# A change to a kernel

A Trainium2 kernel in Tile. Each change is traced through the code before it is run; then its result is given, and at the end why.

## The inputs

From the reference program:

~~~python
kernel_name = 'mk_macaron_d4_jaxref_r8_8adc66'
~~~

The reference program's inputs, by name, type and shape:

~~~text
L0_attn_x: float32 [4, 512, 128]
L0_attn_w_qkv: float32 [384, 128]
L0_attn_w_out: float32 [128, 128]
L0_attn_rel_emb: float32 [129, 8]
L0_ffn_input_patterns: float32 [1024, 128]
L0_ffn_process_input_weights: float32 [512, 1024]
L0_ffn_process_values: float32 [512, 64]
L0_ffn_output_input_weights: float32 [1024, 64]
L0_ffn_output_patterns: float32 [1024, 128]
L1_attn_Wq: float32 [128, 128]
L1_attn_Wk: float32 [128, 128]
L1_attn_Wv: float32 [128, 128]
L1_attn_Wo: float32 [128, 128]
L1_attn_Wb: float32 [128, 16]
L1_attn_bb: float32 [16]
L1_ffn_in_proj_w: float32 [384, 128]
L1_ffn_in_proj_b: float32 [384]
L1_ffn_out_proj_w: float32 [128, 128]
L1_ffn_out_proj_b: float32 [128]
L1_ffn_gate_w: float32 [8, 128]
L1_ffn_gate_b: float32 [8]
L1_ffn_expert_w: float32 [8, 128, 128]
L1_ffn_expert_b: float32 [8, 128]
L1_ffn_ln1_w: float32 [128]
L1_ffn_ln1_b: float32 [128]
L1_ffn_ln2_w: float32 [128]
L1_ffn_ln2_b: float32 [128]
L2_attn_Wqkv: float32 [384, 128]
L2_attn_Wout: float32 [128, 128]
L2_ffn_router_w: float32 [128, 8]
L2_ffn_router_b: float32 [8]
L2_ffn_w1: float32 [8, 128, 1024]
L2_ffn_b1: float32 [8, 1024]
L2_ffn_w2: float32 [8, 512, 128]
L2_ffn_b2: float32 [8, 128]
L3_attn_Wq: float32 [128, 128]
L3_attn_bq: float32 [128]
L3_attn_Wk: float32 [128, 128]
L3_attn_bk: float32 [128]
L3_attn_Wv: float32 [128, 128]
L3_attn_bv: float32 [128]
L3_attn_Wo: float32 [128, 128]
L3_attn_bo: float32 [128]
L3_ffn_wqkv: float32 [2, 128, 1536]
L3_ffn_q_scale: float32 [2, 64]
L3_ffn_k_scale: float32 [2, 64]
L3_ffn_wo: float32 [2, 512, 128]
L3_ffn_ln_g: float32 [2, 128]
L3_ffn_ln_b: float32 [2, 128]
L3_ffn_w1: float32 [2, 128, 682]
L3_ffn_b1: float32 [2, 682]
L3_ffn_w2: float32 [2, 341, 128]
L3_ffn_b2: float32 [2, 128]
~~~

## The kernel

This version passes the check below. Parts that the changes do not touch are left out, as marked.

~~~python
import math
from collections import deque
from contextlib import contextmanager
import numpy as np
import concourse.bass as bass
import concourse.tile as tile
from concourse import mybir
from concourse._compat import with_exitstack
from concourse.bass import ts
from concourse.masks import make_identity
F32, I32 = mybir.dt.float32, mybir.dt.int32
AF = mybir.ActivationFunctionType
ALU = mybir.AluOpType
AX = mybir.AxisListType
P = 128
B, S, D, H, HD = 4, 512, 128, 16, 8
NT = B * S // P
# ... lines 18 to 29 left out
        self.at, self.n = {}, 0
# ... lines 31 to 79 left out
def tile_macaron(ctx, tc, x_in, const_in, vec_in, w0_in, ws_in, ws3_in, w2f_in, w3_in, out):
# ... lines 81 to 134 left out
    def inverse_root(sb, dst, src, name, op, c, eng=None):
# ... lines 136 to 141 left out
        for to, a, b in ((yy, -0.703952253, 1.681913895), (dst, -0.50000016, 1.50000048)):
            eng.tensor_mul(t, yy, yy)
            if eng is nc.vector:
                eng.scalar_tensor_tensor(t, t, a, xx, ALU.mult, ALU.mult)
                eng.scalar_tensor_tensor(to, t, b, yy, ALU.add, ALU.mult)
            else:
                eng.tensor_mul(t, t, xx)
                eng.tensor_scalar(t, t, a, b, ALU.mult, ALU.add)
                eng.tensor_mul(to, t, yy)
# ... lines 151 to 166 left out
    ordered = {"act": False}
    def by_order(i):
        if ordered["act"]:
            tc.keep_in_program_order(i)
    def scaled_by_act(dst, src, b, stats):
# ... lines 172 to 175 left out
        for i in range(TB):
            t = b * TB + i
            by_order(nc.scalar.activation(dst[:, t, :], src[:, t, :], AF.Identity, scale=r[:, i : i + 1], bias=m[:, i : i + 1]))
    def normalize(dst, src, b, pinned=False):
        scaled(dst, src, b, statistics(src, b, None, pinned))
    def turn(b):
        pt = bank("m", "pt_y")
        for t in range(TB):
            transpose_in_order(pt[:, ts(t, P)], y[:, b * TB + t, :])
        by_order(nc.scalar.copy(yT[:, b, :], pt))
# ... lines 186 to 195 left out
    def tick(busy=False):
        clock[0] += 1
        for c in list(chains):
            while c[2] and clock[0] >= c[1] + c[2][0][0] and not (busy and c[2][0][2]):
                busy |= c[2][0][2]
                run(c)
    def leave_normed(b, spare, gap):
        st = []
        spare(1, lambda: st.append(statistics(x, b)), False)
# ... lines 205 to 207 left out
        spare(1, scale, False)
        spare(gap, lambda: turn(b))
        if routed:
            spare(1, lambda: logits(b))
# ... lines 212 to 245 left out
    def l0_ffn(tag):
        with pool(tag) as sb:
# ... lines 248 to 278 left out
            def largest(row, vals, r):
# ... lines 280 to 288 left out
                for i in range(7):
                    halves = [t.rearrange("p (n i k) -> p n i k", i=2, k=64 >> i) for t in (two[i % 2], two[1 - i % 2])]
                    for to, op in enumerate((ALU.max, ALU.min)):
                        nc.vector.tensor_tensor(halves[1][:, :, to, :], halves[0][:, :, 0, :], halves[0][:, :, 1, :], op)
# ... lines 293 to 301 left out
                above, equal = (sb.tile([P, 8, B], F32, tag=n, name=n) for n in ("above", "equal"))
# ... lines 303 to 333 left out
            pq = sb.tile([P, 512], F32, name="pq4")
            nc.vector.tensor_copy(pq[:, 0:256], p4[:, 0:256])
            nc.vector.tensor_copy(pq[:, 256:512], p4[:, 256:512])
            pp = bank("m", "pp")
            mm(pp[:B, :], selb.rearrange("p (b n) -> p b n", n=P)[:, :, 0], pq)
# ... lines 339 to 366 left out
            po = bank("m", "po0")
            for q in range(4):
                mm(po[ts(q, 32), :256], agg, oiw[:64, ts(q, 256)])
            nc.scalar.activation(oa, po[:, :256], AF.Gelu)
            largest(oa, by_neuron(oa, "out"), kept[1])
            po = bank("m", "po1")
            op = W0(w0, "op").rearrange("p (c n) -> p c n", n=D)
            for c in range(8):
                mm(po[ts(c % 4, 32), :D], kept[1][:, c, :], op[:, c, :], c < 4, c >= 4)
            o4 = sb.tile([P, D], F32, name="o4")
            nc.vector.tensor_copy(o4, po[:, :D])
# ... lines 378 to 396 left out
    def l0_attn(l0_tiles):
        pin = tc.keep_in_program_order
        with pool("l0a") as sb:
# ... lines 400 to 414 left out
            def repeated(b):
                twice[b] = sb.tile([P, 16, P], F32, tag="twice", name="twice")
                a = yT[:, b, 0:1]
                for n, to in (([[0, 4], [1, 32]], twice[b][:, 0, :]), ([[32, 15], [0, 2], [1, 64]], twice[b][:, 1:, :])):
                    src = bass.AP(a.tensor, a.offset, [list(a.ap[0])] + n)
                    if len(n) == 2:
                        to = to.rearrange("p (r k) -> p r k", k=32)
                    else:
                        to = to.rearrange("p n (r k) -> p n r k", k=64)
                    pin(nc.scalar.copy(to, src))
            def queries(b):
                pq = bank("m", "pq")
                mm_in_order(pq, wqkv[:, 0:128], yT[:, b, :])
                qT[b] = sb.tile([P, S], F32, tag="qT", name="qT", bufs=2)
                pin(nc.scalar.copy(qT[b], pq))
            def relative(n):
# ... lines 431 to 436 left out
                else:
                    pin(nc.scalar.copy(qe, pe3))
# ... lines 439 to 450 left out
            def keys(b):
                pk = bank("m", "pk")
                mm_in_order(pk, wqkv[:, 128:256], yT[:, b, :])
                for j in range(4):
                    to, mj = kms[b % 2][:, j, 32:], kmask[:, j : j + 1]
                    if j % 2:
                        pin(nc.scalar.activation(to, pk, AF.Copy, scale=mj))
                    else:
                        pin(nc.vector.tensor_scalar_mul(to, pk, mj))
            def values(b, n4):
# ... lines 461 to 463 left out
                to = v2s[b % 2][:, ts(n4, 4), :, :].rearrange("p n g c -> p (n g) c")
                src = pv.rearrange("p (n g d) -> p n g d", g=2, d=HD)
                if n4 % 2:
                    for h in range(2):
                        pin(nc.scalar.copy(to[64 * h : 64 * h + 64, :, VW * h : VW * h + HD], src[64 * h : 64 * h + 64, :, h, :]))
                else:
                    a = const("pm2")
                    mask = bass.AP(a.tensor, a.offset, [list(a.ap[0]), [0, 32], [HD, 2], [1, HD]])
                    pin(nc.vector.tensor_mul(to.rearrange("p n (g c) -> p n g c", c=VW)[:, :, :, :HD], src, mask))
# ... lines 473 to 499 left out
            def turn_weights(n):
                s = steps[n].rearrange("p (a h) k -> p a (h k)", h=2)
                PT = sb.tile([P, 8, P], F32, tag="PT", name="PT", bufs=2)
                for half in range(2):
# ... lines 504 to 506 left out
                    pin(nc.scalar.copy(PT[:, ts(half, 4), :].rearrange("p a b -> p (a b)"), pt))
                steps[n] = PT
            def with_values(n):
                b, t = n // TB, n % TB
                PT = steps.pop(n)
                po = bank("m", "po_l0")
                for hp in range(8):
                    for c in range(4):
                        mm_in_order(
                            po[32 * c : 32 * c + 32, ts(hp, 2 * VW)], PT[:, hp, ts(c, 32)], v2s[b % 2][:, t * 4 + c, hp, :]
                        )
                o = po[:, : H * VW].rearrange("p (h c) -> p h c", c=VW)
# ... lines 519 to 523 left out
            def turn_sums(b):
# ... lines 525 to 528 left out
                pin(nc.scalar.copy(aoT[b], pt))
            def output(b):
                po = bank("m", "po")
                for t in range(TB):
                    mm_in_order(po[:, ts(t, D)], aoT[b][:, ts(t, P)], wo)
                xb = x[:, ts(b, TB), :].rearrange("p t d -> p (t d)")
                pin(nc.vector.tensor_add(xb, po, xb))
# ... lines 536 to 545 left out
            for n in range(-9, NT + 4):
                for place, (part, lag) in enumerate(stages):
# ... lines 548 to 553 left out
                    if n >= 0 or place == 0:
                        tick()
# ... lines 556 to 558 left out
    def marked_keys(sb, src, bias):
        km = sb.tile([P, 4, S], F32, tag="km", name="km", bufs=2)
        for j in range(4):
            mj, bj = kmask[:, j : j + 1], bias[:, j : j + 1]
            if j % 2:
                by_order(nc.scalar.activation(km[:, j, :], src, AF.Identity, scale=mj, bias=bj))
# ... lines 565 to 586 left out
    def dense_attention(sb, prepare, finish, wo, masked, tiles=None):
        vhs, nms = tiles or attention_tiles(sb)
        ordered["act"] = True
# ... lines 590 to 597 left out
        def maxima(step, half):
# ... lines 599 to 601 left out
            pq = bank("q", "pq_at")
            for i in range(2):
                g = half * 2 + i
                mm_in_order(
                    pq[:, i * 512 : i * 512 + nk],
# ... lines 607 to 609 left out
            if not masked:
                a = nm[:, qt, 0:1]
                to = bass.AP(a.tensor, a.offset + 64 * half + HD * (j ^ 1), [list(a.ap[0]), [32, 2]])
                nc.vector.tensor_reduce(to, pq.rearrange("p (i n) -> p i n", i=2), AX.X, ALU.max)
                return
            for i in range(2):
                at = 64 * half + 32 * i + HD * (j ^ 1)
                s = sb.tile([P, S], F32, tag="s", name="s")
                nc.vector.tensor_tensor_reduce(
                    s[:, :nk], pq[:, i * 512 : i * 512 + nk], causal[:, S - nk :], 1.0, -BIG, ALU.add, ALU.max,
# ... lines 620 to 640 left out
        def weights(step, half, pk):
            q0 = step % TB * P if masked else 0
            PT = sb.tile([P, 2, S], F32, tag="PT", name="PT", bufs=4)
            by_order(nc.scalar.activation(PT[:, :, q0:], pk[:, :, q0:], AF.Exp, scale=SC8))
# ... lines 645 to 664 left out
        def end(u):
            b, j = units[u]
            ao, oT = seqs[b]["ao"], oTs.pop(u)
            pt = bank("m", "pt_at")
            for qt in range(TB):
                transpose_in_order(pt[:, ts(qt, P)], oT[:, ts(qt, P)])
# ... lines 671 to 676 left out
        def output(b):
# ... lines 678 to 680 left out
            aoT = sb.tile([P, S], F32, tag="oT", name="aoT")
            by_order(nc.scalar.copy(aoT, pt))
            seqs[b]["aoT"] = aoT
        def project(b):
            po = bank("m", "po_ao")
            for t in range(TB):
                mm_in_order(po[:, ts(t, D)], seqs[b]["aoT"][:, ts(t, P)], wo)
            finish(b, po.rearrange("p (t d) -> p t d", d=D))
            del seqs[b]
        oTs = {}
        for u, (b, j) in enumerate(units):
# ... lines 692 to 697 left out
            if j == 0:
                for at, f in prepare(b, seq(b)["vh"], seq(b)):
                    if b or at >= -LEAD:
                        later.setdefault((n + math.floor(at), int(at % 1 * 2)), []).append(f)
                    else:
# ... lines 703 to 705 left out
                        else:
                            tick()
        for n in range(-LEAD, n_steps + 5):
            for half in range(2):
# ... lines 710 to 718 left out
                if 1 <= n <= n_steps:
                    with_values(n - 1, half)
                    if half and n % TB == 0:
                        u = n // TB - 1
                        oTs[u] = sb.tile([P, S], F32, tag="oT", name="oT")
                        by_order(nc.scalar.copy(oTs[u], pos.pop(u)))
                fs = later.pop((n, half), ())
                tick(bool(fs))
# ... lines 727 to 729 left out
        ordered["act"] = False
    def l1_ffn(tag, xb, l1_tiles):
        with pool(tag) as sb, banks(tag + "ps", **MIX):
# ... lines 733 to 735 left out
            def prepare(b, vh, seq):
# ... lines 737 to 756 left out
                def queries():
                    pq = bank("m", "pq1")
                    mm_in_order(pq, WS(ws, "1f_wq"), seq["in"])
                    seq["q"] = sb.tile([P, S], F32, tag="qT", name="qT", bufs=2)
                    by_order(nc.scalar.activation(seq["q"], pq, AF.Identity, bias=bq))
                def keys():
# ... lines 763 to 765 left out
                    by_order(nc.scalar.copy(kT, pk))
# ... lines 767 to 776 left out
    def l1_experts(sb, b):
# ... lines 778 to 787 left out
        def gates():
            pl = bank("m", "pl")
            for t in range(TB):
                mm_in_order(pl[:, ts(t, 8)], yT[:, b, ts(t, P)], WS(ws, "gate"))
            g = st["g"] = sb.tile([P, TB, 8], F32, tag="g", name="g", bufs=2)
            r = st["r"] = sb.tile([P, TB], F32, tag="s8", name="s8", bufs=2)
            nc.vector.tensor_add(g, pl[:, : TB * 8].rearrange("p (t e) -> p t e", e=8), rows(VEC(vec, "gate_b"), TB))
            nc.vector.tensor_reduce(r, g, AX.X, ALU.max)
            nc.vector.tensor_sub(g, g, bcast(r, 8))
            by_order(nc.scalar.activation(g, g, AF.Exp))
        def choice():
            g, r = st["g"], st["r"]
            nc.vector.tensor_reduce(r, g, AX.X, ALU.add)
            nc.vector.reciprocal(r, r)
            nc.vector.tensor_mul(g, g, bcast(r, 8))
            oh1 = first_max(sb, g, "oh1")
            g2 = sb.tile([P, TB, 8], F32, tag="g2", name="g2")
            nc.vector.scalar_tensor_tensor(g2, oh1, -4.0, g, ALU.mult, ALU.add)
            oh2 = first_max(sb, g2, "oh2")
            nc.vector.tensor_add(oh1, oh1, oh2)
            nc.vector.tensor_mul(g, g, oh1)
        def turn_gates():
            pt = bank("m", "pt_g")
            for t in range(TB):
                transpose_in_order(pt[:8, ts(t, P)], st["g"][:, t, :])
            st["gT"] = sb.tile([8, S], F32, tag="gT", name="gT")
            by_order(nc.scalar.copy(st["gT"], pt[:8, :]))
        def biases():
            pb = bank("m", "pb")
            for t in range(TB):
                mm_in_order(pb[:, ts(t, D)], st["gT"][:, ts(t, P)], eb[:8, :])
            nc.vector.tensor_add(yb, yb, pb.rearrange("p (t d) -> p t d", d=D))
        def products(t):
            if "e" in psum["bufs"]:
                pe = [bank("e", "pe1") for _ in range(2)]
            else:
                p = bank("q" if "q" in psum["bufs"] else "d", "pe1")
                pe = [p[:, 0:512], p[:, 512:1024]]
            for half in range(2):
                mm_in_order(pe[half], yT[:, b, ts(t, P)], ew[:, ts(half, 512)])
            st["pe", t] = pe
        def sum_up(pe, t, n):
            yt = y[:, b * TB + t, :]
            for e in range(n):
                nc.vector.scalar_tensor_tensor(yt, pe[e // 4][:, ts(e % 4, D)], st["g"][:, t, e : e + 1], yt, ALU.mult, ALU.add)
        def experts(t):
            sum_up(st.pop(("pe", t)), t, 8)
        def shared_experts(t):
            pe = st.pop(("pe", t))
            tmp = sb.tile([P, 4, D], F32, tag="by_act", name="by_act", bufs=2)
            for e in range(4):
                nc.scalar.activation(tmp[:, e, :], pe[1][:, ts(e, D)], AF.Identity, scale=st["g"][:, t, 4 + e : 5 + e])
            sum_up(pe, t, 4)
            po = bank("m", "pe_sum")
            for e in range(4):
                mm_in_order(po[:, :D], ident, tmp[:, e, :], e == 0, e == 3)
            yt = y[:, b * TB + t, :]
            nc.vector.tensor_add(yt, yt, po[:, :D])
        def both(t):
            products(t)
            experts(t)
        def residual():
            eng.tensor_add(xb, xb, yb)
        spare = chain(b)
        spare(2, statistics_of_y, False)
        spare(4, lambda: affine(1), False)
        spare(4, lambda: turn(b))
        alone = b == B - 1 and routed
        if alone:
            spare(1, lambda: products(0))
        spare(2, gates)
        spare(2, choice, False)
        if alone:
            spare(1, lambda: products(1))
        spare(3, turn_gates)
        spare(2, biases)
        if alone:
            spare(1, lambda: products(2))
        for t in range(TB):
            if alone:
                spare(1, lambda t=t: shared_experts(t), False)
                if t == 0:
                    spare(1, lambda: products(3))
            else:
                spare(2, lambda t=t: both(t))
        spare(1, statistics_of_y, False)
        spare(4, lambda: affine(2), False)
        spare(2, residual, False)
        leave_normed(b, spare, 2)
    def linear_tiles(sb):
        vms = []
        for i in range(2):
            vms.append(sb.tile([P, TB, 4, D], F32, name=f"vm{i}"))
            nc.gpsimd.memset(vms[i], 0.0)
        return vms
    def l1_attn(vms):
# ... lines 884 to 889 stand in the diff
                    begin_sequence(b)
                    seqs[b] = {
                        "qkv": sb.tile([P, TB, 400], F32, tag="qkv", name="qkv", bufs=2),
                        "sq": sb.tile([P, TB, 256], F32, tag="sq", name="sq"),
                    }
# ... lines 895 to 902 stand in the diff
                qkv, vm = seqs[b]["qkv"], vms[b % 2]
                rn = sb.tile([P, TB * 32], F32, tag="rn", name="rn")
                nc.vector.tensor_reduce(rn, seqs[b].pop("sq").rearrange("p t (h d) -> p (t h) d", d=HD), AX.X, ALU.add)
# ... lines 906 to 912 stand in the diff
                for t in range(TB):
                    a = vm[:, t, 0, 0:1]
                    to = bass.AP(a.tensor, a.offset, [list(a.ap[0]), [32, 4], [D + HD, 4], [1, HD]])
                    nc.vector.tensor_mul(
                        to, qkv[:, t, 256:384].rearrange("p (g j d) -> p g j d", g=4, j=4),
                        beta[:, t, :].rearrange("p (g j) -> p g j", g=4)[:, :, :, None].to_broadcast([P, 4, 4, HD]),
                    )
            def to_features(n):
                b, t = n // TB, n % TB
                qkv = seqs[b]["qkv"]
                pt = bank("m", "pt_1a")
# ... lines 924 to 930 stand in the diff
            def scores(n):
                qkT, qm = steps[n]["qkT"], steps[n].pop("qm")
                PT = sb.tile([P, H, P], F32, tag="PT", name="PT", bufs=2)
                for half in range(2):
                    pss = bank("d", "ps_1a")
                    for i in range(2):
                        g = 2 * half + i
                        mm_in_order(
                            pss[:, ts(i, 512)], qkT[32 * g : 32 * g + 32, 1, :],
                            qm[32 * g : 32 * g + 32].rearrange("p j l -> p (j l)"),
# ... lines 941 to 947 stand in the diff
                    else:
                        nc.vector.tensor_mul(to, pss.rearrange("p (h l) -> p h l", l=P), rows(const("m1"), 8))
                steps[n]["PT"] = PT
            def with_values(n):
                b, t = n // TB, n % TB
                vm, st = vms[b % 2], steps[n]
                po = bank("m", "po_1a")
                if t:
                    mm_in_order(po[:, :P], seqs[b]["state"], st["qkT"][:, 0, :], True, False)
                for j in range(4):
                    for g in range(4):
                        mm_in_order(
                            po[32 * g : 32 * g + 32, :P], vm[:, t, j, 32 * g : 32 * g + 32], st["PT"][:, 4 * g + j, :],
                            t == 0 and j == 0, j == 3,
                        )
                if t < TB - 1:
                    pst = bank("o", "pst")
                    a = vm[:, t, 0, 0:1]
                    v = bass.AP(a.tensor, a.offset, [list(a.ap[0]), [32, 4], [D + HD, 4], [1, HD]])
                    mm_in_order(pst[:, :D], seqs[b]["qkv"][:, t, 128:256], v)
                    new = sb.tile([P, P], F32, tag="state", name="state", bufs=2)
                    nc.vector.tensor_mul(new, pst[:, :D], const("bd8"))
                    if t:
# ... lines 971 to 977 stand in the diff
                pz = bank("m", "pz_1a")
                mm_in_order(pz[:, :D], steps.pop(n)["oT"], wo)
                xt = x[:, b * TB + t, :]
                nc.vector.tensor_add(xt, pz[:, :D], xt)
                if t == TB - 1:
                    leave_normed(b, chain(b), 3)
                    del seqs[b]
            for n in range(-6, NT + 3):
                for part, lag in ((project, -6), (to_features, -1), (scores, 0), (with_values, 1), (output, 2)):
# ... lines 987 to 993 stand in the diff
        nc.sync.dma_start(yd.rearrange("(p t) d -> p t d", t=NT)[:, ts(b, TB), :], y[:, ts(b, TB), :])
        pl = bank("m", "pl2")
        for t in range(TB):
            mm_in_order(pl[:, ts(t, 8)], yT[:, b, ts(t, P)], WS(ws, "2f_rw"))
        nc.vector.tensor_add(
            routed["g"][:, ts(b, TB), :], pl[:, : TB * 8].rearrange("p (t e) -> p t e", e=8), rows(VEC(vec, "2f_rb"), TB)
        )
    def l2_ffn(tag):
        ready.clear()
        with pool(tag) as sb, banks(tag + "ps", a=2, g=2, t=2, m=2):
            l2_slots(sb)
    def l2_slots(sb):
        od = dram.tile([P * SLOTS, D], F32, tag="od", name="od")
        g = routed.pop("g")
        softmax8(sb, g)
        oh = first_max(sb, g, "oh")
        cum = [sb.tile([P, NT, 8], F32, name=f"cum{i}") for i in range(2)]
        src = oh
        for i in range(4):
            n, dst = 1 << i, cum[i % 2]
            nc.vector.tensor_copy(dst[:, :n, :], src[:, :n, :])
            nc.vector.tensor_add(dst[:, n:, :], src[:, n:, :], src[:, : NT - n, :])
            src = dst
        before = sb.tile([P, NT, 8], F32, name="before")
        nc.vector.tensor_sub(before, src, oh)
        pos = bank("m", "pos")
        flat = lambda v: v.rearrange("p t e -> p (t e)")
        mm(pos[:, 128:136], ones, src[:, NT - 1, :])
        mm(pos[:, 0:128], ones, flat(before), True, False)
        mm(pos[:, 0:128], const("m1"), flat(oh), False, True)
        ni = sb.tile([P, 8], I32, name="ni")
        nf, base, end = (sb.tile([P, 8], F32, name=n) for n in ("nf", "base", "end"))
        nc.vector.tensor_scalar_add(ni, pos[:, 128:136], float(P - 1))
        nc.vector.tensor_scalar(ni, ni, 7, None, ALU.arith_shift_right)
        nc.vector.tensor_copy(nf, ni)
        tri = sb.tile([P, 8, 8], F32, name="tri")
        nc.vector.tensor_mul(tri, rows(nf, 8), const("lower8").rearrange("p (e i) -> p e i", i=8))
        nc.vector.tensor_reduce(base, tri, AX.X, ALU.add)
        nc.vector.tensor_add(end, base, nf)
        past = sb.tile([P, SLOTS, 8], F32, name="past")
        nc.vector.tensor_tensor(past, bcast(const("iota")[:, :SLOTS], 8), rows(end, SLOTS), ALU.is_ge)
        es = sb.tile([P, SLOTS], F32, name="es")
        nc.vector.tensor_reduce(es, past, AX.X, ALU.add)
        ei = sb.tile([P, SLOTS], I32, name="ei")
        nc.vector.tensor_scalar_min(ei, es, 7.0)
        to = sb.tile([P, NT, 8], F32, name="to")
        nc.vector.scalar_tensor_tensor(to, rows(base, NT), float(P), pos[:, 0:128].rearrange("p (t e) -> p t e", e=8), ALU.mult, ALU.add)
        nc.vector.tensor_mul(to, to, oh)
        at, di, qi = (sb.tile([P, NT], I32, name=n) for n in ("at", "di", "qi"))
        df, slot, place = (sb.tile([P, NT], F32, name=n) for n in ("df", "slot", "place"))
        nc.vector.tensor_reduce(df, to, AX.X, ALU.add)
        nc.vector.tensor_scalar_add(at, df, -1.0)
        nc.vector.tensor_scalar(qi, at, 7, None, ALU.arith_shift_right)
        nc.vector.tensor_scalar(di, at, P - 1, None, ALU.bitwise_and)
        nc.vector.tensor_copy(slot, qi)
        nc.vector.tensor_copy(place, di)
        in_place = sb.tile([P, NT, P], F32, name="in_place")
        in_slot = sb.tile([P, NT, SLOTS], F32, name="in_slot")
        nc.vector.tensor_tensor(in_slot, rows(const("iota")[:, :SLOTS], NT), bcast(slot, SLOTS), ALU.is_equal)
        nc.vector.tensor_mul(in_slot, in_slot, bcast(const("row1"), SLOTS))
        pi = bank("m", "pi")
        for t in range(NT):
            nc.vector.tensor_scalar(in_place[:, t, :], const("iota"), place[:, t : t + 1], None, ALU.is_equal)
            mm(pi[:, :SLOTS], in_place[:, t, :], in_slot[:, t, :], t == 0, t == NT - 1)
        come = sb.tile([P, SLOTS], I32, name="come")
        nc.vector.tensor_scalar(come, pi[:, :SLOTS], -1.0, 0.0, ALU.add, ALU.max)
        w, xT, hT, out_rows = {}, {}, {}, {}
        def load(s):
            e = nc.values_load(ei[0:1, s : s + 1], engines=[mybir.EngineType.SP], min_val=0, max_val=7)
            w[s] = sb.tile([P, W2F.n], F32, tag="w", name="w", bufs=5)
            nc.sync.dma_start(w[s], w2f_in[bass.ds(e, 1), :, :].rearrange("e p n -> (e p) n"))
        def fetch(s):
            xg = sb.tile([P, D], F32, tag="xg", name="xg", bufs=4)
            nc.gpsimd.indirect_dma_start(xg, None, yd[:, :], bass.IndirectOffsetOnAxis(ap=come[:, s : s + 1], axis=0))
            xT[s] = xg
        def to_features(s):
            pt = bank("t", "pt_x")
            transpose_in_order(pt[:, :P], xT[s])
            xT[s] = sb.tile([P, P], F32, tag="xT", name="xT", bufs=3)
            nc.scalar.copy(xT[s], pt[:, :P])
        def hidden(s):
# ... lines 1075 to 1080 left out
            for c in range(4):
                sg = sb.tile([P, P], F32, tag="sg", name="sg", bufs=4)
                nc.scalar.activation(sg, pg[:, ts(c, P)], AF.Sigmoid, bias=b1[:, 4 + c : 5 + c])
                nc.vector.scalar_tensor_tensor(hT[s][:, c, :], pa[:, ts(c, P)], b1[:, c : c + 1], sg, ALU.add, ALU.mult)
            del xT[s]
        def result(s):
            po = bank("m", "po2")
            w2 = W2F(w[s], "w2")
            for c in range(4):
                mm_in_order(po[:, :D], hT[s][:, c, :], w2[:, ts(c, D)], c == 0, c == 3)
            o = sb.tile([P, D], F32, tag="o", name="o", bufs=4)
            nc.vector.tensor_add(o, po[:, :D], W2F(w[s], "b2"))
# ... lines 1093 to 1100 left out
        for b in range(B):
# ... lines 1102 to 1106 left out
            spare = chain(b)
            spare(0, update, False)
            leave_normed(b, spare, 2)
# ... lines 1110 to 1117 left out
    def l2_attn(v4s):
        pin = tc.keep_in_program_order
        with pool("l2a") as sb:
# ... lines 1121 to 1129 left out
            def repeated(b):
                four[b] = sb.tile([P, 16, 4, 32], F32, tag="four", name="four")
                a = yT[:, b, 0:1]
                pin(nc.scalar.copy(four[b], bass.AP(a.tensor, a.offset, [list(a.ap[0]), [32, 16], [0, 4], [1, 32]])))
# ... lines 1134 to 1144 left out
            def keys(b, js):
                if b not in kms:
                    kms[b] = sb.tile([P, 4, S], F32, tag="km", name="km", bufs=2)
                for j in js:
                    to, mj = kms[b][:, j, :], kmask[:, j : j + 1]
                    if j % 2:
                        pin(nc.scalar.activation(to, qk[b, "k"], AF.Identity, scale=mj))
                    else:
                        pin(nc.vector.tensor_scalar_mul(to, qk[b, "k"], mj))
            def values(b, n4):
# ... lines 1155 to 1157 left out
                to = v4s[b % 2][:, ts(n4, 4), :, :].rearrange("p n g c -> p (n g) c")
                src = pv.rearrange("p (n r d) -> p n r d", r=4, d=HD)
                if n4 % 2:
                    for r in range(4):
                        at = slice(32 * r, 32 * r + 32)
                        pin(nc.scalar.copy(to[at, :, VW * r : VW * r + HD], src[at, :, r, :]))
                else:
                    a = const("pm4")
                    mask = bass.AP(a.tensor, a.offset, [list(a.ap[0]), [0, 16], [HD, 4], [1, HD]])
                    pin(nc.vector.tensor_mul(to.rearrange("p n (r c) -> p n r c", c=VW)[:, :, :, :HD], src, mask))
            def scores(n):
# ... lines 1169 to 1171 left out
                pss = [bank("s", "ps_2a") for _ in range(4)]
                for t2 in range(2):
                    for c in range(4):
                        for g in range(4):
                            k = 32 * ((n % TB + t2) * 4 + c)
                            mm_in_order(
                                pss[g][32 * c : 32 * c + 32, ts(t2, P)].rearrange("p (j k) -> p j k", k=32),
# ... lines 1179 to 1183 left out
                for g in range(4):
                    pin(nc.vector.tensor_add(
                        s[:, :, ts(g, 4), :], pss[g][:, :256].rearrange("p (t j k) -> p t j k", t=2, k=32), mask
# ... lines 1187 to 1195 left out
            def turn_weights(n):
# ... lines 1197 to 1201 left out
                pin(nc.scalar.copy(PT.rearrange("p a b -> p (a b)"), pt))
                steps[n] = PT
            def with_values(n):
                b, t = n // TB, n % TB
                PT = steps.pop(n)
                po = bank("m", "po_2a")
                for g in range(4):
                    for c in range(4):
                        mm_in_order(
                            po[32 * c : 32 * c + 32, ts(g, 4 * VW)], PT[:, g, ts(c, 32)], v4s[b % 2][:, t * 4 + c, g, :]
                        )
                o = po[:, : H * VW].rearrange("p (h c) -> p h c", c=VW)
# ... lines 1214 to 1218 left out
            def turn_sums(b):
# ... lines 1220 to 1223 left out
                pin(nc.scalar.copy(aoT[b], pt))
            def output(b):
                po = bank("m", "po")
                for t in range(TB):
                    mm_in_order(po[:, ts(t, D)], aoT[b][:, ts(t, P)], WS(ws, "2a_o"))
                xb = x[:, ts(b, TB), :].rearrange("p t d -> p (t d)")
                pin(nc.vector.tensor_add(xb, po, xb))
# ... lines 1231 to 1240 left out
            for n in range(-9, NT + 4):
                for place, (part, lag) in enumerate(stages):
# ... lines 1243 to 1248 left out
                    if n >= 0 or place == 0:
                        tick()
# ... lines 1251 to 1279 left out
    def l3_ffn(w3, tag, first, rb):
        with pool(tag) as sb, banks(tag + "ps", d=3, m=2):
# ... lines 1282 to 1291 left out
            def act_copy(dst, src):
                tc.keep_in_program_order(nc.scalar.copy(dst, src))
# ... lines 1294 to 1315 left out
            def project(step):
# ... lines 1317 to 1324 left out
                sq = sb.tile([P, 16, 64], F32, tag="sq", name="sq")
                act(sq.rearrange("p h d -> p (h d)"), p, AF.Square)
# ... lines 1327 to 1337 left out
                nc.vector.tensor_reduce(rn, sq, AX.X, ALU.add)
# ... lines 1339 to 1404 left out
            def with_values(step):
# ... lines 1406 to 1408 left out
                po = bank("m", "po3")
                for fc in range(4):
                    for w, v in enumerate((st["vb"], st["v"])):
                        for r in range(2):
                            h = 2 * fc + r
                            mm_in_order(
                                po[64 * r : 64 * r + 64, fc * P + w * 64 : fc * P + w * 64 + 64],
                                v[:, ts(h, 64)], PT[:, r * 4 + fc, ts(w, 64)],
                            )
                if t == 0:
                    u_state[u]["oT"] = rb.tile([P, 4, S], F32, tag="oT", name="oT")
                nc.vector.tensor_copy(u_state[u]["oT"][:, :, ts(t, P)], po.rearrange("p (c n) -> p c n", n=P))
                s_state.pop(step - 1, None)
            whole = slice(0, S)
            def attended(u, at=whole):
                l, b = units[u]
                oT = u_state[u]["oT"]
                n = at.stop - at.start
                pz = bank("m", "pz")
                for fc in range(4):
                    mm_in_order(
                        pz[:, :n], W(l, "wo").rearrange("p (c n) -> p c n", n=D)[:, fc, :], oT[:, fc, at], fc == 0, fc == 3
# ... lines 1431 to 1436 left out
            def mean(u, at=whole):
# ... lines 1438 to 1441 left out
                sq = u_state[u]["sq", at.start] = tmp("sq2")
                act(sq[:, :n], h2[:, at], AF.Square)
            def variance(u, at=whole):
                sq, n = u_state[u].pop(("sq", at.start)), (at.stop - at.start) // P
                pv = bank("m", "pvar")
                for t in range(n):
                    mm_in_order(pv[:, 2 * t : 2 * t + 2], sq[:, ts(t, P)], onesm[:, 0:2])
# ... lines 1449 to 1502 left out
            if first:
                for l in range(2):
# ... lines 1505 to 1508 left out
                    for half, name in ((0, "b1a"), (1, "b1g")):
                        for c, (at, n) in enumerate(HCH):
                            i = 2 * (3 * half + c)
                            mm_in_order(pn[:n, i : i + 2], w1[:, half * HID + at : half * HID + at + n], w3[:, a : a + 2])
                            to = W(l, name)[:n, c : c + 1]
                            nc.vector.tensor_add(to, to, pn[:n, i + 1 : i + 2])
# ... lines 1515 to 1525 left out
            for n in range(-2, n_steps + 6):
                for place, (part, lag) in enumerate((
                    (project, 0), (to_features, 2), (exponentials, 4), (weights, 3), (turn_weights, 5), (with_values, 6)
                )):
# ... lines 1530 to 1533 left out
                    tick()
# ... lines 1535 to 1537 left out
            if first:
                spare = chain(units[last][1])
                for f in rest:
                    spare(1, lambda f=f: f(last, whole), f is not spread)
                    if f is variance:
                        spare(1, lambda: leave(units[last - 1][1]))
# ... lines 1544 to 1631 left out
def _layouts(d):
# ... lines 1633 to 1669 left out
    for l in range(2):
        qkv, w2, b1 = d["L3_ffn_wqkv"][l], d["L3_ffn_w2"][l], d["L3_ffn_b1"][l]
# ... lines 1672 to 1675 left out
        q, k = qkv[:, 0:512], qkv[:, 512:1024]
        qs, ks = d["L3_ffn_q_scale"][l], d["L3_ffn_k_scale"][l]
        parts = {
            "wq": q, "wk": k, "tab": tab, "wv": qkv[:, 1024:1536],
# ... lines 1680 to 1710 left out
~~~

## The check

Each version is built for the chip and then run in the instruction-level simulator with its race detector on. The run must end, and the outputs must be finite and agree with the reference within bounds. A version can fail by a data race, a semaphore race, a deadlock, NaN or inf, wrong values, a read of memory that it has not written, or a refusal by the build. The simulator fills memory that was never written with NaN and refuses most reads of bytes that still belong to an earlier tile. Tile gives a tile its slot at its first write; tiles of one tag take their slots in the order in which the code first writes them, while other ready work may be reordered; a deadlock over slots is found when the kernel is built.

## Change 1, to the kernel above

~~~diff
--- before.py
+++ after.py
@@ -884,6 +884,7 @@
         with pool("l1a") as sb, banks("l1aps", d=2, m=3, o=1):
             w, wo = WS(ws, "1a_w"), WS(ws, "1a_wo")
             seqs, steps = {}, {}
+            ordered["act"] = True
             def project(n):
                 b, t = n // TB, n % TB
                 if t == 0:
@@ -895,8 +896,8 @@
                 qkv, sq = seqs[b]["qkv"], seqs[b]["sq"]
                 pq = bank("m", "pq_1a")
                 mm_in_order(pq[:, :400], yT[:, b, ts(t, P)], w)
-                nc.scalar.activation(sq[:, t, :], pq[:, 0:256], AF.Square)
-                nc.scalar.copy(qkv[:, t, :], pq[:, :400])
+                by_order(nc.scalar.activation(sq[:, t, :], pq[:, 0:256], AF.Square))
+                by_order(nc.scalar.copy(qkv[:, t, :], pq[:, :400]))
                 if t == TB - 1:
                     scale(b)
             def scale(b):
@@ -906,7 +907,7 @@
                 inverse_root(sb, rn, rn, "ir128", ALU.max, 1e-24)
                 beta = sb.tile([P, TB, H], F32, tag="beta", name="beta")
                 nc.vector.tensor_add(beta, qkv[:, :, 384:400], rows(VEC(vec, "1a_bb"), TB))
-                nc.scalar.activation(beta, beta, AF.Sigmoid)
+                by_order(nc.scalar.activation(beta, beta, AF.Sigmoid))
                 qk = qkv[:, :, 0:256].rearrange("p t (h d) -> p t h d", d=HD)
                 r4 = rn.rearrange("p (t h) -> p t h", t=TB)[:, :, :, None].to_broadcast([P, TB, 32, HD])
                 nc.vector.tensor_mul(qk, qk, r4)
@@ -924,7 +925,7 @@
                 for i in range(2):
                     transpose_in_order(pt[:, ts(i, P)], qkv[:, t, ts(i, P)])
                 qkT = sb.tile([P, 2, P], F32, tag="qkT", name="qkT", bufs=3)
-                nc.scalar.copy(qkT.rearrange("p a b -> p (a b)"), pt[:, 0:256])
+                by_order(nc.scalar.copy(qkT.rearrange("p a b -> p (a b)"), pt[:, 0:256]))
                 qm = sb.tile([P, 4, P], F32, tag="qm", name="qm", bufs=2)
                 nc.vector.tensor_tensor(qm, rows(qkT[:, 0, :], 4), bcast(kmask, P), ALU.mult)
                 steps[n] = {"qkT": qkT, "qm": qm}
@@ -941,7 +942,7 @@
                         )
                     to = PT[:, ts(half, 8), :]
                     if half:
-                        nc.scalar.copy(to.rearrange("p h l -> p (h l)"), pss)
+                        by_order(nc.scalar.copy(to.rearrange("p h l -> p (h l)"), pss))
                         nc.gpsimd.affine_select(
                             to, to, pattern=[[0, 8], [1, P]], base=0, channel_multiplier=-1, compare_op=ALU.is_ge, fill=0.0
                         )
@@ -971,7 +972,7 @@
                         nc.gpsimd.tensor_add(new, new, seqs[b]["state"])
                     seqs[b]["state"] = new
                 oT = sb.tile([P, P], F32, tag="oT", name="oT", bufs=2)
-                nc.scalar.copy(oT, po[:, :P])
+                by_order(nc.scalar.copy(oT, po[:, :P]))
                 steps[n] = {"oT": oT}
             def output(n):
                 b, t = n // TB, n % TB
@@ -987,7 +988,8 @@
                     if 0 <= n - lag < NT:
                         part(n - lag)
                     if part == project or n >= -1 and part != output:
-                        tick()
+                        tick(n < -1)
+            ordered["act"] = False
     yd = dram.tile([P * NT, D], F32, name="yd")
     routed = {}
     def logits(b):
~~~

### Trace

1. The diff, in order.
 - `ordered["act"] = True` at the start of `l1_attn`: `by_order` now pins ACT instructions, including those in `turn` and other chain parts.
 - `project`: the Square into `sq` (tag "sq") and the copy into `qkv` (tag "qkv", bufs=2), both out of an "m" bank, become pinned.
 - `scale`: the Sigmoid on `beta` is pinned.
 - `to_features`: the copy into `qkT` (bufs=3) is pinned.
 - `scores`: the half 1 copy from a "d" bank into `PT` (bufs=2) is pinned.
 - `with_values`: the copy into `oT` (bufs=2) is pinned.
 - The loop: `tick()` becomes `tick(n < -1)`, then `ordered["act"] = False` follows the loop.
 No shape, dtype, index or buffer count changes.

2. Operand legality. Every wrapped call is the same ACT instruction with the same operands. ScalarE may read PSUM and write SBUF, as the Trainium skill's PSUM page states. `by_order(i)` only calls `tc.keep_in_program_order(i)`. No new name is read; `ordered` is defined in the enclosing function. Nothing fails on operands.

3. The tick. The loop starts at n=-6. For n=-6..-2 only `project` ticks, now with busy=True. In `tick`, a part whose third field is true is skipped while busy, so heavy chain parts move later. Could `project` then read an unturned `yT`? `project(0)` and `project(4)` call `begin_sequence(b)` first, at n=-6 and n=-2. Its body is left out, so whether it finishes that sequence's chain cannot be checked in print. `dense_attention` already delays parts with `tick(bool(fs))`. The printed lines show no failure here.

4. Lags. The call is `part(n - lag)`. At trip n the code order is `project(n+6)`, `to_features(n+1)`, `scores(n)`, `with_values(n-1)`, `output(n-2)`. First trip n=-6: `project(0)` only. At n=-1: `project(5)`, `to_features(0)`. At n=2: `project(8)`, `to_features(3)`, `scores(2)`, `with_values(1)`, `output(0)`. Last trip n=18: none but `output(16)`, which is out of range; the last real `output(15)` is at n=17.

5. Small tags under a pinned queue. Can an ACT write wait for a slot freed only by later ACT work?
 - `qkT`, bufs=3: `to_features(3)` at n=2 is the fourth tile and needs tile 0's slot. Tile 0's last reader is `with_values(0)` at n=1. Earlier in code, so it closes.
 - `PT`, bufs=2: `scores(2)` at n=2 needs `PT` 0, read last by `with_values(0)` at n=1. Closes.
 - `oT`, bufs=2: `with_values(2)` at n=3 needs `oT` 0, read by `output(0)` at n=2. Closes.
 - `sq`: `project(8)` needs the tile of b=1, read by `scale(1)` inside `project(7)` at n=1. Closes.

6. The tag "qkv", bufs=2. Tiles are made at t == 0: b=0 by `project(0)` at n=-6, b=1 by `project(4)` at n=-2, b=2 by `project(8)` at n=2. The third takes its slot at its first write, `by_order(nc.scalar.copy(qkv[:, t, :], pq[:, :400]))`. That slot must come from b=0. Who still reads b=0?
 - `scale(0)` ran in `project(3)` at n=-3.
 - `to_features(3)` reads `qkv[:, 3, ...]` at n=2, after `project(8)` in code.
 - `with_values(2)` has t=2 < 3, so it runs `mm_in_order(pst[:, :D], seqs[b]["qkv"][:, t, 128:256], v)`. It is called at n=3.
 So the slot for b=2 waits for two readers that come later in code.

7. Does any of those readers depend on ACT work later than the waiting copy? `with_values(2)` issues, before the `pst` matmul and in order on PE, matmuls that read `st["PT"][:, 4 * g + j, :]` for all g and j. Heads 8..15 of that `PT` come from half 1 of `scores(2)`, at n=2, whose write is `by_order(nc.scalar.copy(to.rearrange(...), pss))`. That copy follows `project(8)`'s copy in code, and both are now pinned on ACT. The chain is:
 - the ACT copy of `project(8)` waits for the b=0 slot;
 - the slot waits for `with_values(2)`'s `pst` matmul;
 - that matmul stands behind PE matmuls needing `PT` 2;
 - `PT` 2 half 1 needs the ACT copy of `scores(2)`;
 - that copy may not precede the ACT copy of `project(8)`.
 This is a closed cycle.

8. How did the kernel before the change get through? A count of bufs=2 with a lead of 6 seems to contradict passing. There, the ACT copies were plain, so the copy of `scores(2)` could go ahead of the blocked `project(8)` copy. PE could go on as well: `project(8)` and `project(9)` hold two of the three "m" banks, and the third serves `to_features(3)`, `with_values(1)`, `output(0)`, `to_features(4)` and `with_values(2)` in turn. The `pst` matmul then frees b=0. Thus the passing version depends on ACT reordering, which the pins remove.

9. Can anything printed break the cycle? `seqs[b]` is deleted only after `output` at t=3, which does not move the last reader earlier. The `qkv` tile is 400·4·4 = 6400 bytes per partition, but a third slot is not given by `bufs=2`. The same-name `PT` or `pst` bank ("o", one slot) adds only further waits. The reset to False comes after the whole loop, so it cannot unpin n=2. The cycle recurs for b=3 at `project(12)`, n=6, against `with_values(6)` at n=7.

10. Other faults. Tile still draws all semaphores, so the pins add no unsynchronised access. Values would be unchanged apart from the unseen `begin_sequence` question in step 3, which is only possible. The slot cycle is certain on every schedule that respects the pins, and it is met when the build places instructions. The forecast is a deadlock over the third `qkv` tile.

Verdict before the run: it deadlocks (chance of passing: 7 in 100).

### Result

The version deadlocked.

~~~text
DeadlockException: Deadlock detected!
Tile qkv_6184 (needed by I-6189, InstTensorCopy from kernel.py::900) is waiting for a slot of tag 'qkv' (without tag= or offset=, a tile's tag is its name) of pool 'l1a' (bufs=2); all of that tag's slots are held by qkv_5955, qkv_6026.
Tile pz_1a_6254 (needed by I-6255, InstMatmult from kernel.py::126) is waiting for a slot of tag 'm' of pool 'l1aps' (bufs=3); all of that tag's slots are held by po_1a_6218, pq_1a_6186, pt_1a_6190.
If the tiles on a line above must be live at the same time, raise bufs= for their tag or give some of them another tag.
  line 1708, in kernel: with tile.TileContext(nc) as tc:
~~~

## Trying a fix

Steps 6 and 7 found this fault: `qkv_6184` is the third tile of `qkv`, needed by the pinned copy at line 900, while `qkv_5955` and `qkv_6026` hold both slots. Moving `project` to lag -4 puts `project(8)` at n=4, after `with_values(2)` at n=3, without a third 6400-byte slot.

~~~diff
--- before.py
+++ after.py
@@ -985,5 +985,5 @@
                     del seqs[b]
             for n in range(-6, NT + 3):
-                for part, lag in ((project, -6), (to_features, -1), (scores, 0), (with_values, 1), (output, 2)):
+                for part, lag in ((project, -4), (to_features, -1), (scores, 0), (with_values, 1), (output, 2)):
                     if 0 <= n - lag < NT:
                         part(n - lag)
~~~

Every reader of the b=0 `qkv` tile now stands in code before the third tile's first write, and the same holds for `project(12)` at n=8 against `with_values(6)` at n=7. `scale(b)` still precedes `to_features(4 * b)`, in the same trip. No space is added. The risk is that `begin_sequence` is called two trips later against the ticks, so chain parts interleave differently under the pins; its body is left out. That seems the smaller risk. Chance of passing: 82 in 100.

The patched version passed the check.

The run confirms that the pins and `tick(n < -1)` pass the check with `project` at lag -4; the patched version was not run on a chip. The patch cures the fault and gives up two trips of `project`'s lead, not any part of the change. The shift of `begin_sequence` brought no failure, though its body is left out. Another place is `bufs=3` on `qkv`, untried, with 6400 bytes more per partition.

## Why change 1 failed

In a pinned queue, a write that waits for a slot also holds every later pinned copy, so no reader of the tile in that slot may need any of those copies, either itself or through an instruction that must run before it. The rule on slots comes from the message and the check's text; the pinning comes from `tc.keep_in_program_order(i)`. Before the change the long lead and `bufs=2` already stood together, but later plain copies could be scheduled ahead of the blocked one.

On a chip. The build stops while the instructions are being ordered, so no program exists and nothing reaches a chip.

The trace in hindsight. The forecast of a deadlock was right, and steps 6 and 7 decided it. The message shows an earlier closure than step 7's `PT` chain: all three "m" banks are held by tiles that a pinned ACT copy has to empty, so PE already stands at `output(0)`. Step 7's chain holds as well.

Step 6 is false in "two readers that come later in code": `with_values(1)`, at n=2, also reads sequence 0's `qkv`, so there are three.

Step 8 is false in letting "the third" bank serve `to_features(3)`, `with_values(1)` and `output(0)`: `project(9)` comes only at n=3, so two banks were free for them.

Step 5 is false in "Tile 0's last reader is `with_values(0)` at n=1": `with_values` reads `st["qkT"]` only under `if t:`, so for step 0 the last reader is `scores(0)` at n=0. The slot still closes. Step 5's `sq` line assumes the pool's default buffer count, which is not printed.

Step 3's doubt rested on the left-out `begin_sequence`. The patched version kept `tick(n < -1)` and passed, so the busy tick does no harm at lag -4.

To carry over. When instructions on one engine become pinned in program order in a pipelined loop, find each first write that waits for a slot, and check whether any reader of the tile in that slot, or an instruction that must run before that reader, needs a bank or tile that only a later pinned instruction on that engine frees or fills.
